# A change to a kernel

A Trainium2 kernel in raw Bass. Each change is traced through the code before it is run; then its result is given, and at the end why.

## The reference

~~~python
import numpy as np
import jax
import jax.numpy as jnp
def _softmax(x, axis=-1):
    return jax.nn.softmax(x, axis=axis)
def _gelu(x):
    return jax.nn.gelu(x, approximate=True)
def _silu(x):
    return jax.nn.silu(x)
def _sigmoid(x):
    return jax.nn.sigmoid(x)
def _layernorm(x, axis=-1, eps=1e-05):
    m = jnp.mean(x, axis=axis, keepdims=True)
    v = jnp.var(x, axis=axis, keepdims=True)
    return (x - m) / jnp.sqrt(v + eps)
def _scatter_add(tgt, idx, src, axis=0):
    return tgt.at[idx].add(src)
def _segment_sum(src, seg, n):
    return jax.ops.segment_sum(src, seg, n)
kernel_name = 'mk_adaln_d1_jaxref_r8_40161d'
def setup_inputs(seed: int=0):
    np.random.seed(seed)
    _w = jnp.asarray
    def _L0_attn_setup():
        import jax, jax.numpy as jnp
        import numpy as np
        B, L, E, H = (4, 128, 128, 16)
        D = E // H
        SPARSITY = 0.4
        NEG_INF = jnp.float32(-1e+30)
        key = jax.random.key(seed)
        ks = jax.random.split(key, 8)
        s = 0.02
        return {'hidden_states': jax.random.normal(ks[0], (B, L, E), jnp.float32), 'qkv_w': jax.random.normal(ks[1], (3 * E, E), jnp.float32) * s, 'qkv_b': jax.random.normal(ks[2], (3 * E,), jnp.float32) * s, 'r_w1': jax.random.normal(ks[3], (E // 4, E), jnp.float32) * s, 'r_b1': jax.random.normal(ks[4], (E // 4,), jnp.float32) * s, 'r_w2': jax.random.normal(ks[5], (H, E // 4), jnp.float32) * s, 'r_b2': jax.random.normal(ks[6], (H,), jnp.float32) * s}
    _L0_attn_in = _L0_attn_setup()
    def _L0_ffn_setup():
        import jax, jax.numpy as jnp
        import numpy as np
        B, T, D, E = (4, 128, 128, 8)
        HD = 4 * D
        key = jax.random.key(seed)
        k1, k2, k3, k4 = jax.random.split(key, 4)
        std = 0.5 * D ** (-0.5)
        bound = 3.0 ** 0.5 * std
        x = jax.random.normal(k1, (B, T, D), dtype=jnp.float32)
        router_w = jax.random.normal(k2, (E, D), dtype=jnp.float32) * 0.02
        expert_fc = jax.random.uniform(k3, (E, D, HD), dtype=jnp.float32, minval=-bound, maxval=bound)
        expert_proj = jax.random.normal(k4, (E, D, HD), dtype=jnp.float32) * 0.02
        return {'x': x, 'router_w': router_w, 'expert_fc': expert_fc, 'expert_proj': expert_proj}
    _L0_ffn_in = _L0_ffn_setup()
    _L0_c = _w((lambda *s: np.random.randn(*s).astype(np.float32) * 0.05)(1, 128))
    _L0_wmod = _w((lambda *s: np.random.randn(*s).astype(np.float32) * 0.05)(128, 6 * 128) * 128 ** (-0.5))
    _d = {'L0_attn_hidden_states': _L0_attn_in['hidden_states'], 'L0_attn_qkv_w': _L0_attn_in['qkv_w'], 'L0_attn_qkv_b': _L0_attn_in['qkv_b'], 'L0_attn_r_w1': _L0_attn_in['r_w1'], 'L0_attn_r_b1': _L0_attn_in['r_b1'], 'L0_attn_r_w2': _L0_attn_in['r_w2'], 'L0_attn_r_b2': _L0_attn_in['r_b2'], 'L0_ffn_router_w': _L0_ffn_in['router_w'], 'L0_ffn_expert_fc': _L0_ffn_in['expert_fc'], 'L0_ffn_expert_proj': _L0_ffn_in['expert_proj'], 'L0_c': _L0_c, 'L0_wmod': _L0_wmod}
    _x0 = _d['L0_attn_hidden_states']
    _d['L0_attn_hidden_states'] = jax.random.normal(jax.random.fold_in(jax.random.key(seed), 1), (1, 2048, 128), dtype=_x0.dtype)
    del _x0
    return _d
def reference(L0_attn_hidden_states, L0_attn_qkv_w, L0_attn_qkv_b, L0_attn_r_w1, L0_attn_r_b1, L0_attn_r_w2, L0_attn_r_b2, L0_ffn_router_w, L0_ffn_expert_fc, L0_ffn_expert_proj, L0_c, L0_wmod):
    def _L0_attn_ref(hidden_states, qkv_w, qkv_b, r_w1, r_b1, r_w2, r_b2):
        import jax, jax.numpy as jnp
        import numpy as np
        B, L, E, H = (4, 128, 128, 16)
        D = E // H
        SPARSITY = 0.4
        NEG_INF = jnp.float32(-1e+30)
        bsz, tgt_len, embed_dim = hidden_states.shape
        qkv = (hidden_states @ qkv_w.T + qkv_b).reshape(bsz, tgt_len, 3, H, D)
        qkv = jnp.transpose(qkv, (2, 0, 3, 1, 4))
        q, k, v = (qkv[0], qkv[1], qkv[2])
        h1 = jax.nn.relu(hidden_states @ r_w1.T + r_b1)
        routing_logits = jax.nn.sigmoid(h1 @ r_w2.T + r_b2)
        routing_scores = jax.nn.sigmoid(routing_logits)
        attn = jnp.einsum('bhqd,bhkd->bhqk', q, k) / jnp.sqrt(jnp.float32(D))
        k_keep = max(1, int(tgt_len * SPARSITY))
        rs_t = jnp.transpose(routing_scores, (0, 2, 1))
        _, top_idx = jax.lax.top_k(rs_t, k_keep)
        keep = jnp.zeros((bsz, H, tgt_len), dtype=bool)
        keep = keep.at[jnp.arange(bsz)[:, None, None], jnp.arange(H)[None, :, None], top_idx].set(True)
        sparse = jnp.where(keep[:, :, None, :], attn, NEG_INF)
        w = jax.nn.softmax(sparse.astype(jnp.float32), axis=-1).astype(q.dtype)
        out = jnp.einsum('bhqk,bhkd->bhqd', w, v)
        out = jnp.transpose(out, (0, 2, 1, 3)).reshape(bsz, tgt_len, embed_dim)
        return out
    def _L0_ffn_ref(x, router_w, expert_fc, expert_proj):
        import jax, jax.numpy as jnp
        import numpy as np
        B, T, D, E = (4, 128, 128, 8)
        HD = 4 * D
        logits = jnp.einsum('btd,ed->bte', x, router_w)
        probs = jax.nn.softmax(logits, axis=-1)
        expert_ids = jnp.argmax(probs, axis=-1)
        mask = jax.nn.one_hot(expert_ids, E, dtype=x.dtype)
        h = jnp.einsum('btd,edh->ebth', x, expert_fc)
        h = jnp.square(jax.nn.relu(h))
        out_e = jnp.einsum('ebth,edh->ebtd', h, expert_proj)
        output = jnp.einsum('ebtd,bte->btd', out_e, mask)
        return output
    x = L0_attn_hidden_states
    mod = (_silu(L0_c) @ L0_wmod).reshape(L0_c.shape[0], 6, 1, -1)
    sa, ca, ga, sb, cb, gb = (mod[:, 0], mod[:, 1], mod[:, 2], mod[:, 3], mod[:, 4], mod[:, 5])
    ga = (2 * (ga >= 0) - 1) * jnp.maximum(jnp.abs(ga), 0.25)
    gb = (2 * (gb >= 0) - 1) * jnp.maximum(jnp.abs(gb), 0.25)
    h = _layernorm(x, axis=-1) * (1 + ca) + sa
    x = x + ga * _L0_attn_ref(h, L0_attn_qkv_w, L0_attn_qkv_b, L0_attn_r_w1, L0_attn_r_b1, L0_attn_r_w2, L0_attn_r_b2)
    h = _layernorm(x, axis=-1) * (1 + cb) + sb
    x = x + gb * _L0_ffn_ref(h, L0_ffn_router_w, L0_ffn_expert_fc, L0_ffn_expert_proj)
    return x
_drawn_inputs = setup_inputs
def setup_inputs(seed=0):
    import zlib
    import numpy as np
    out = dict(_drawn_inputs(seed))
    spreads = {}
    factors = {'L0_attn_qkv_w': 8.0,
     'L0_attn_qkv_b': 8.0,
     'L0_attn_r_w1': 8.0,
     'L0_attn_r_b1': 8.0,
     'L0_attn_r_w2': 8.0}
    for name, (base, spread) in spreads.items():
        noise = np.random.default_rng([zlib.crc32(name.encode()), seed]).standard_normal(out[name].shape)
        drawn = base * np.exp(spread * noise) if base else spread * noise
        out[name] = jnp.asarray(drawn.astype(out[name].dtype))
    for name, factor in factors.items():
        out[name] = (out[name] * factor).astype(out[name].dtype)
    return out
~~~

## The kernel

This version passes the check below. Parts that the changes do not touch are left out, as marked.

~~~python
import itertools
from contextlib import ExitStack
import concourse.bass as bass
from concourse import mybir
P = 128
F32 = mybir.dt.float32
BF16 = mybir.dt.bfloat16
FP16 = mybir.dt.float16
I32 = mybir.dt.int32
U32 = mybir.dt.uint32
ALU = mybir.AluOpType
ACT = mybir.ActivationFunctionType
AX = mybir.AxisListType
L = 2048
E = 128
H = 16
D = E // H
KEEP = int(L * 0.4)
NT = L // P
NP = H // 2
RH = E // 4
EPS = 1e-5
REM = KEEP - 6 * P
GAP = P - REM
BLOCKS = 7
SHARED = 3
STEPS = 13
EVEN_ORDER = [0, 1, 2, 4, 5, 6, 3]
ODD_ORDER = [3, 0, 1, 2, 4, 5, 6]
STEP_BLOCK = EVEN_ORDER + ODD_ORDER[1:]
NOT_KEPT = 1023.0
PARTS = 3
KROWS = 6 * D
SROWS = KROWS + PARTS
SUNITS = 64
TURNED = [4, 5, 6, 0, 1, 2]
STEP_COLUMN = [TURNED.index(x) for x in EVEN_ORDER[:6]] + [6] + [7 + TURNED.index(x) for x in ODD_ORDER[1:]]
SCORE_COLS = [[(3 * P, 6 * P + REM), (0, 3 * P)], [(10 * P, 13 * P), (6 * P + GAP, 10 * P)]]
LEAD = 46
UNITS = list(range(SUNITS))
for after, kind in ((60, "turn_k"), (54, "turn_m_even"), (22, "turn_m_odd"), (9, "index"), (5, "turn_o")):
    UNITS.insert(after + 1, kind)
RING = 3
NE = 8
HD = 4 * E
SLOT_TILES = NT + NE
assert len(UNITS) % RING == 0
ROUNDS = 11
CHUNKS = 8
CT = L // CHUNKS
# ... lines 51 to 84 left out
def has(i, step):
    return not isinstance(i, int) or 0 <= i + step < NP
def product(engine, factor, i):
    return factor * i if isinstance(i, int) else engine.snap(factor * i)
def build(nc, x, w_q, w_kv, b_q, b_kv, w_r1, b_r1, w_r2, b_r2, c_col, wmod, w_route, w_fc, w_proj, const, out):
    _, at = constants()
    NCONST = const.shape[1]
    q_parts_dram = nc.dram_tensor("q_parts_dram", (H, PARTS, D, L), BF16, kind="Internal").ap()
    kv_dram = nc.dram_tensor("kv_dram", (L * H, 2 * D), F32, kind="Internal").ap()
    slots_dram = nc.dram_tensor("slots_dram", (SLOT_TILES * P, E), F32, kind="Internal").ap()
    y_dram = nc.dram_tensor("y_dram", (SLOT_TILES * P, E), F32, kind="Internal").ap()
    with ExitStack() as ctx:
        def sb(name, shape, dt=F32):
            return ctx.enter_context(nc.sbuf_tensor(name, shape, dt))
        def ps(name, shape, dt=F32):
            return ctx.enter_context(nc.psum_tensor(name, shape, dt))
        def sem(name):
            return ctx.enter_context(nc.semaphore(name))
        X = sb("X", [P, NT, E])
        C = sb("C", [P, NCONST])
        WQ = sb("WQ", [P, E])
        WKV = sb("WKV", [P, 2 * E])
# ... lines 107 to 109 left out
        WMOD = sb("WMOD", [P, 6 * E])
        BQ = sb("BQ", [P, 1])
        BKV = sb("BKV", [P, 2 * E])
# ... lines 113 to 127 left out
        XN = sb("XN", [P, NT, E])
        HT = sb("HT", [P, SLOT_TILES * P])
        H1 = sb("H1", [P, 512])
        R0 = sb("R0", [P, CT])
        R = sb("R", [P, CT])
        QBUF = sb("QBUF", [P, 3 * L + PARTS * L // 2])
        QF = QBUF[:, 0:L]
        QR = QBUF[:, L:3 * L].rearrange("p (a l) -> p a l", a=2)
        QP = QBUF[:, 3 * L:].bitcast(BF16).rearrange("p (a l) -> p a l", a=PARTS)
        WE = QBUF[:, 0:NE * 2 * HD].rearrange("p (n c) -> p n c", n=NE)
        KV = sb("KV", [P, NT, 2 * E])
# ... lines 139 to 144 left out
        GT = sb("GT", [P, CT])
        EQ = sb("EQ", [P, CT])
# ... lines 147 to 152 left out
        ABUF = sb("ABUF", [P, 2 * L])
        rP = sb("rP", [P, NT])
        rA = sb("rA", [P, NT])
        BP = sb("BP", [P, 2, 2, NT * BLOCKS], FP16)
# ... lines 157 to 160 left out
        G = sb("G", [P, 2, STEPS, 2 * D])
        KR = sb("KR", [P, 2, 2, STEPS, D])
        KS = sb("KS", [P, 2, STEPS, 64], BF16)
        RS = sb("RS", [P, 2, P], BF16)
        VS = sb("VS", [P, 2, STEPS, 32])
        KTM = sb("KTM", [P, 2, STEPS * P], BF16)
        KTE = sb("KTE", [P, 2, STEPS * P], BF16)
        QSM = sb("QSM", [P, 2, L], BF16)
        QSE = sb("QSE", [P, 2, L], BF16)
        identb = sb("identb", [P, P], BF16)
        MXU = sb("MXU", [P, 2, SUNITS])
        NM = sb("NM", [P, 3, 2 * NT])
        SM = sb("SM", [P, 2, PARTS, NT], BF16)
        MT = sb("MT", [PARTS * NT, 2, P], BF16)
        PR = sb("PR", [P, 2, L])
# ... lines 176 to 179 left out
        OS = sb("OS", [P, 512])
        REC = sb("REC", [P, 4, 4, 2])
        AT = sb("AT", [P, NT, E])
# ... lines 183 to 187 left out
        WROUTE = sb("WROUTE", [P, NE])
# ... lines 189 to 191 left out
        LM = sb("LM", [P, 4, NT])
        LE = KTM[:, 0, 0:2 * 6 * P].bitcast(F32).rearrange("p (a c) -> p a c", a=6)
        OH = sb("OH", [P, NE, NT])
        OHB = sb("OHB", [P, NE * NT], BF16)
        TOT = sb("TOT", [P, NE, NT])
        CUM = sb("CUM", [P, 1 + NE * NT])
        EN = sb("EN", [P, 6, NE])
        ENI = sb("ENI", [P, 2, NE], I32)
        SLB = sb("SLB", [P, NE, NT])
        SLC = sb("SLC", [P, NE, NT])
        slotF = sb("slotF", [P, NT])
        slot = sb("slot", [P, NT], I32)
        TE = KTM[:, 1, 0:2 * SLOT_TILES * NE].bitcast(F32).rearrange("p (s e) -> p s e", e=NE)
        TEF = sb("TEF", [P, SLOT_TILES])
        TEI = sb("TEI", [P, SLOT_TILES], I32)
# ... lines 207 to 209 left out
        WB = QSM[:, :, :].bitcast(F32)
        RELU = QSE[:, :, :].bitcast(F32)
        RL, R2 = RELU[:, 0, :].rearrange("p (a c) -> p a c", a=2), RELU[:, 1, :].rearrange("p (a c) -> p a c", a=2)
        WFC, WPROJ = WB[:, :, 0:HD], WB[:, :, HD:]
        YG = XN[:, :, :]
        HS = KV[:, :, :].rearrange("p t c -> p (t c)")[:, 0:SLOT_TILES * P].rearrange("p (t e) -> p t e", e=E)
        H2T = AT[:, :, :].rearrange("p t e -> p (t e)")
        YS = PR[:, :, :].rearrange("p a c -> p (a c)")[:, 0:SLOT_TILES * P].rearrange("p (t e) -> p t e", e=E)
        ST = ps("ST", [P, 2, 1024])
        SC = ps("SC", [P, RING, 512])
        OP = ps("OP", [P, 512])
        MP, MI = SC[:, 1, :], SC[:, 2, :]
        def bank(pos):
            return SC[:, pos % RING, :]
        def bank16(pos):
            return SC[:, pos % RING, :].bitcast(BF16)
        def cc(name):
            a, b = at[name]
            return C[:, a:b]
        ident, same_head, before = cc("ident"), cc("same_head"), cc("before")
# ... lines 230 to 271 left out
        v_ready = sem("v_ready")
# ... lines 273 to 303 left out
        exp_done = sem("exp_done")
        pv_done = sem("pv_done")
        o_copied = sem("o_copied")
# ... lines 307 to 349 left out
        LEAD_UNITS = list(range(36)) + ["turn_m_even"] + list(range(36, LEAD))
        KT1_POS = len(LEAD_UNITS) % RING
        @block.sync
        def _(sp):
# ... lines 354 to 363 left out
            for part in range(PARTS):
                sp.dma_start(q_parts_dram[:, part, :, :], QP[:, part, :]).then_inc(qparts_out, 16)
            sp.wait_ge(kv_biased, NT // 2)
            sp.dma_start(kv_t, KV[:, :, :]).then_inc(kv_out, 16)
            sp.wait_ge(qparts_out, 16 * PARTS)
            sp.wait_ge(init_pool, 5)
            def load_q(dst, i, par, loaded):
                for e in range(2):
                    src = q_parts_dram[bass.ds(2 * i + e, 1), :, :, :].rearrange("h a d l -> (h a d) l")
                    for row, n in ((0, 3), (3, 2), (5, 1)):
                        sp.dma_start(dst[64 * e + D * row:64 * e + D * (row + n), par, :],
                                     src[0:D * n, :]).then_inc(loaded, 16)
            def m_rows(i, par, e):
                sp.wait_ge([mt_even, mt_odd][e], i + 1)
                dst = QSE[64 * e + KROWS:64 * e + SROWS, par, :].rearrange("a (t q) -> a t q", q=P)
                sp.dma_start(dst, MT[:, e, :]).then_inc([mrow_even, mrow_odd][e], 16)
            def feed(i, b):
                if has(i, 1):
                    if has(i, -1):
                        sp.wait_ge(st_filled, 2 * STEPS * i)
                    load_q(QSE, i + 1, 1 - b, [qse_even, qse_odd][1 - b])
                m_rows(i, b, 1)
                if has(i, 2):
                    sp.wait_ge(s_filled, SUNITS * (i + 1))
                    load_q(QSM, i + 2, b, [qsm_even, qsm_odd][b])
                if has(i, 1):
                    m_rows(i + 1, 1 - b, 0)
# ... lines 391 to 416 left out
        def _(pool):
# ... lines 418 to 421 left out
            pool.wait_ge(pool_step, next_step())
            nc.gpsimd.memset(VS[:, :, :, :], 0.0).then_inc(pool_step, 1)
            pool.wait_ge(pool_step, next_step())
            nc.gpsimd.memset(RS[:, :, :], 0.0).then_inc(init_pool, 1)
# ... lines 426 to 439 left out
            for b in range(2):
# ... lines 441 to 443 left out
                pool.wait_ge(pool_step, next_step())
                nc.gpsimd.memset(VS[:, b, 0:6, D:D + 1], 1.0).then_inc(pool_step, 1)
                pool.wait_ge(pool_step, next_step())
                nc.gpsimd.memset(VS[:, b, 7:13, 16 + D:16 + D + 1], 1.0).then_inc(pool_step, 1)
                pool.wait_ge(pool_step, next_step())
                nc.gpsimd.tensor_copy(VS[0:64, b, 6, D:D + 1], holds[0:64, :]).then_inc(pool_step, 1)
                pool.wait_ge(pool_step, next_step())
                nc.gpsimd.tensor_copy(VS[64:128, b, 6, 16 + D:16 + D + 1], holds[64:128, :]).then_inc(pool_step, 1)
                pool.wait_ge(pool_step, next_step())
            pool.wait_ge(w_in, 16 * 9)
            def add_bias(n):
                pool.wait_ge(kv_ready, n + 1)
                kv2 = KV[:, 2 * n:2 * n + 2, :]
                nc.gpsimd.tensor_tensor(kv2, kv2, BKV[:, :].rearrange("p (a c) -> p a c", a=1).to_broadcast([P, 2, 2 * E]),
                                        ALU.add).then_inc(kv_biased, 1)
# ... lines 459 to 468 left out
            def onehot(i, b):
                pool.wait_ge(idx_mm, i - 1)
                pool.wait_ge(prep_ready, i)
                pool.sem_inc(paced, 1)
                nc.gpsimd.tensor_copy(rP[:, :], rF[:, :, bass.ds(2 * i, 1)].rearrange("p t a -> p (t a)"))\
                    .then_inc(places_taken, 1)
                pool.wait_ge(places_taken, i - 1)
                pool.sem_inc(paced, 1)
                for t in range(NT):
                    last = nc.gpsimd.tensor_scalar(A1[:, b, 0, t, :], place16[:, :], rP[:, t:t + 1], None, ALU.is_equal)
                last.then_inc(onehot_ready, 1)
            def gathers(i, b):
                pool.wait_ge(idx_ready, i + 1)
                if has(i, -1):
                    pool.wait_ge(v_ready, i)
                    pool.sem_inc(paced, 1)
                for s in range(STEPS):
                    pool.indirect_dma_start(
                        G[:, b, s, :], None, kv_dram, bass.IndirectOffsetOnAxis(ap=idx[:, b, s:s + 1].bitcast(U32), axis=0),
                        bounds_check=L * H - 1, oob_is_err=False).then_inc(gathered, 16)
            def prep(i, b):
                pool.wait_ge(gathered, 16 * STEPS * (i + 1))
                pool.sem_inc(paced, 1)
                k = G[:, b, :, 0:D]
# ... lines 493 to 495 left out
                def rep(ap, n):
                    return ap.rearrange("p s (a d) -> p s a d", a=1).to_broadcast([P, STEPS, n, D])
                def stack(c, n):
                    return KS[:, b, :, D * c:D * (c + n)].rearrange("p s (a d) -> p s a d", a=n)
# ... lines 500 to 519 left out
            def prep_v(i, b):
                pool.wait_ge(prep_ready, i + 1)
                if has(i, -2):
                    pool.wait_ge(pv_done, STEPS * (i - 1))
                    pool.sem_inc(paced, 1)
                nc.gpsimd.tensor_copy(VS[:, b, 0:6, 0:D], G[:, b, 0:6, D:2 * D]).then_inc(v_step, 1)
                pool.wait_ge(v_step, 3 * i + 1)
                pool.sem_inc(paced, 1)
                nc.gpsimd.tensor_copy(VS[:, b, 7:13, 16:16 + D], G[:, b, 7:13, D:2 * D]).then_inc(v_step, 1)
                pool.wait_ge(v_step, 3 * i + 2)
                pool.sem_inc(paced, 1)
                nc.gpsimd.tensor_copy(VS[0:64, b, 6, 0:D], G[0:64, b, 6, D:2 * D]).then_inc(v_step, 1)
                pool.wait_ge(v_step, 3 * i + 3)
                pool.sem_inc(paced, 1)
                nc.gpsimd.tensor_copy(VS[64:128, b, 6, 16:16 + D], G[64:128, b, 6, D:2 * D])\
                    .then_inc(v_ready, 1)
            gathers(0, 0)
            prep(0, 0)
# ... lines 538 to 542 left out
            def prepare(i, b):
                gathers(i, b)
                prep(i, b)
                if has(i, 1):
                    onehot(i + 1, 1 - b)
                prep_v(i, b)
# ... lines 549 to 564 left out
            def take_fc(n, b):
                e = pool.value_load(TEI[0:1, bass.ds(n, 1)], min_val=0, max_val=NE - 1)
                if not isinstance(n, int):
                    pool.wait_ge(up_done, n - 1)
                    pool.sem_inc(paced, 1)
                nc.gpsimd.tensor_copy(WFC[:, b, :], WE[:, bass.ds(e, 1), 0:HD].rearrange("p a c -> p (a c)"))\
                    .then_inc(fc_ready, 1)
# ... lines 572 to 585 left out
        def _(act):
# ... lines 587 to 621 left out
            for n in range(NT // 2):
                act.wait_ge(kv_done, n + 1)
                nc.scalar.activation(KV[:, 2 * n:2 * n + 2, :].rearrange("p t c -> p (t c)"),
                                     [OP[:, :], MI][n % 2], ACT.Copy).then_inc(kv_ready, 1)
                if n == 2:
                    act.wait_ge(qpart_p, 1)
# ... lines 628 to 630 left out
            def copy_kt(i, b, pos):
                act.wait_ge(ktr_done, i + 1)
                nc.scalar.activation(KTM[64:128, b, 6 * P:13 * P], bank16(pos)[64:128, 0:7 * P], ACT.Copy)\
                    .then_inc(kt_odd, 1)
            def copy_o(i):
                act.wait_ge(pv_done, STEPS * (i + 1))
                if has(i, -1):
                    act.wait_ge(otr_done, i)
                nc.scalar.activation(OS[:, :], OP[:, :], ACT.Copy).then_inc(o_copied, 1)
            KT_STEP = UNITS.index("turn_k") * STEPS // len(UNITS)
            def take_columns(i, b):
                act.wait_ge(onehot_odd, i)
                act.wait_ge(idx_mm, i - 1)
                nc.scalar.activation(rA[:, :], rF[:, :, bass.ds(2 * i + 1, 1)].rearrange("p t a -> p (t a)"), ACT.Copy)\
                    .then_inc(rA_ready, 1)
                nc.scalar.activation(BP[:, b, :, :], B1[:, bass.ds(2 * i, 2), :, :].rearrange("p e t c -> p e (t c)"),
                                     ACT.Copy).then_inc(bp_ready, 1)
                act.wait_ge(rA_ready, i - 1)
            def distances(i, b, t):
                places = rA[:, t:t + 1] if has(i, -2) else rF[:, t, 2 * i + 1:2 * i + 2]
                nc.scalar.activation(apart[:, t, :], place16[:, :], ACT.Abs, scale=-1.0, bias=places)\
                    .then_inc(apart_ready, 1)
            def onehot_of_distances(i, b):
                act.wait_ge(apart_ready, NT * (i + 1))
                if has(i, -2):
                    act.wait_ge(idx_mm, i - 1)
                nc.scalar.activation(A1[:, b, 1, :, :], apart[:, :, :], ACT.Relu, scale=-1.0, bias=ones[:, 0:1])\
                    .then_inc(onehot_odd, 1)
# ... lines 659 to 672 left out
            def weights(i, b):
                steps_before, halves_before = product(act, STEPS, i), product(act, 2 * STEPS, i)
                for s in range(STEPS):
                    for half in range(2):
                        act.wait_ge(st_filled, halves_before + 2 * s + half + 1)
                        if has(i, -1) or s >= 2:
                            act.wait_ge(pv_done, steps_before + s - 1)
                        nc.scalar.activation(PR[:, (b + s) % 2, 1024 * half:1024 * half + 1024], ST[:, half, :], ACT.Exp,
                                             scale=float(D) ** -0.5).then_inc(exp_done, 1)
                    if s == 0 and has(i, -1):
                        copy_o(i - 1)
# ... lines 684 to 700 left out
            def turned2(g):
                act.wait_ge(xt2_done, g + 1)
                nc.scalar.activation(H2T[:, 512 * g:512 * g + 512], ST[:, g // 2, 512 * (g % 2):512 * (g % 2) + 512],
                                     ACT.Identity, bias=mod_col[:, 3:4], scale=one_cb[:, 0:1])\
                    .then_inc(h2_ready, 1)
# ... lines 706 to 720 left out
            def relu(n, b):
                act.wait_ge(up_done, n + 1)
                if not isinstance(n, int) or n >= 2:
                    act.wait_ge(sq_done, n - 1)
                nc.scalar.activation(RL[:, b, :], SC[:, b, :], ACT.Relu).then_inc(relu_done, 1)
            def y_out_of_psum(n, b):
                act.wait_ge(down_done, n + 1)
                nc.scalar.activation(YS[:, bass.ds(n, 1), :].rearrange("p a e -> p (a e)"), ST[:, b, 0:E], ACT.Copy)\
                    .then_inc(y_ready, 1)
# ... lines 730 to 739 left out
        def _(dve):
# ... lines 741 to 746 left out
            def statistics(g):
                dve.wait_ge(x_in[g], 16)
                for t in range(4 * g, 4 * g + 4):
                    v.bn_stats(stats[:, t, :], X[:, t, :]).then_inc(stats_ready, 1)
                for t in range(4 * g, 4 * g + 4):
                    dve.wait_ge(stats_ready, 8 * g + t - 4 * g + 1)
                    v.bn_aggr(mv[:, t, :], stats[:, t, :]).then_inc(stats_ready, 1)
            def normalize1(g):
                dve.wait_ge(std_ready, g + 1)
                v.reciprocal(rstd[:, 4 * g:4 * g + 4], std[:, 4 * g:4 * g + 4]).then_inc(dve_step, 1)
                dve.wait_ge(dve_step, next_step())
                for t in range(4 * g, 4 * g + 4):
                    v.tensor_scalar(XN[:, t, :], X[:, t, :], mv[:, t, 0:1], rstd[:, t:t + 1], ALU.subtract,
                                    ALU.mult).then_inc(xn_ready, 1)
# ... lines 761 to 771 left out
            dve.wait_ge(mod_done, 1)
            v.tensor_copy(mod_col[:, :], OP[:, 0:6]).then_inc(mod_ready, 1)
            dve.wait_ge(mod_ready, 1)
            v.tensor_scalar(one_ca[:, :], mod_col[:, 1:2], 1.0, None, ALU.add).then_inc(mod_ready, 1)
# ... lines 776 to 819 left out
            T = cand[:, ROUNDS, 0:1]
# ... lines 821 to 864 left out
            def index(i, b, pos):
                dve.wait_ge(idx_mm, i + 1)
                if has(i, -2):
                    dve.wait_ge(gathered, 16 * STEPS * (i - 1))
                v.scalar_tensor_tensor(idx[:, b, :], bank(pos)[:, 0:STEPS], float(H),
                                       row_add[:, bass.ds(STEPS * i, STEPS)],
                                       ALU.mult, ALU.add).then_inc(idx_ready, 1)
            def maximum(b, u, pos, units_before):
                e, half = u // 32, u % 2
                a, z = SCORE_COLS[e][half]
                dve.wait_ge(s_filled, units_before + u + 1)
                v.tensor_reduce(MXU[:, b, u:u + 1], bank(pos)[:, 0:z - a], AX.X, ALU.max)\
                    .then_inc(s_reduced, 1)
            def split_max(i, b, e):
                k = 5 * (2 * i + e)
                dve.wait_ge(s_reduced, SUNITS * i + 32 * (e + 1))
                v.tensor_reduce(NM[:, 0, 0:NT], MXU[:, b, 32 * e:32 * e + 32].rearrange("p (n two) -> p n two", two=2),
                                AX.X, ALU.max, negate=True).then_inc(m_chain, 1)
                dve.wait_ge(m_chain, k + 1)
                if has(i, -1):
                    dve.wait_ge([mtr_even, mtr_odd][e], i)
                for part in range(PARTS - 1):
                    v.tensor_copy(SM[:, e, part, :], NM[:, part, 0:NT]).then_inc(m_chain, 1)
                    dve.wait_ge(m_chain, k + 2 * part + 2)
                    v.tensor_tensor(NM[:, part + 1, 0:NT], NM[:, part, 0:NT], SM[:, e, part, :], ALU.subtract)\
                        .then_inc(m_chain, 1)
                    dve.wait_ge(m_chain, k + 2 * part + 3)
                v.tensor_copy(SM[:, e, 2, :], NM[:, 2, 0:NT]).then_inc([m_split_even, m_split_odd][e], 1)
            def copy_mt(i, e, pos):
                dve.wait_ge([mtr_even, mtr_odd][e], i + 1)
                if has(i, -1):
                    dve.wait_ge([mrow_even, mrow_odd][e], 16 * i)
                v.tensor_copy(MT[:, e, :], bank16(pos)[0:PARTS * NT, 0:P]).then_inc([mt_even, mt_odd][e], 1)
            def copy_kt(i, b, pos):
                dve.wait_ge(ktr_done, i + 1)
                v.tensor_copy(KTM[0:64, b, 0:7 * P], bank16(pos)[0:64, 0:7 * P]).then_inc(kt_even, 1)
            def copy_kte(i, b):
                dve.wait_ge(kt_odd, i + 1)
                dve.wait_ge(kt_even, i + 1)
                if has(i, -2):
                    dve.wait_ge(st_filled, 2 * STEPS * (i - 1))
                v.tensor_copy(KTE[:, b, :], KTM[:, b, :]).then_inc(kte_ready, 1)
            def normalize(i, pos):
                dve.wait_ge(otr_done, i + 1)
                t = bank(pos).rearrange("p (b g c) -> p b g c", b=4, g=4)
                if has(i, -1):
                    dve.wait_ge(o_norm, 2 * i)
                v.reciprocal(REC[:, :, :, :], t[:, :, :, D::16]).then_inc(rec_ready, 1)
                dve.wait_ge(rec_ready, i + 1)
                for e in range(2):
                    dst = AT[:, :, bass.ds(2 * D * i + D * e, D)].rearrange("p (g b) d -> p b g d", g=4)
                    v.tensor_tensor(dst, t[:, :, :, 16 * e:16 * e + D],
                                    REC[:, :, :, e:e + 1].to_broadcast([P, 4, 4, D]), ALU.mult)\
                        .then_inc(o_norm, 1)
            def onehot(i, b):
                for t in range(NT):
                    last = v.tensor_scalar(A1[:, b, 0, t, :], place16[:, :], rF[:, t, 2 * i:2 * i + 1], None,
                                           ALU.is_equal)
                last.then_inc(onehot_ready, 1)
            def columns(h0, h1):
                for h in range(h0, h1):
                    e = h % 2
                    v.tensor_tensor(B0[:, h, :, :], aF[:, :, h:h + 1].to_broadcast([P, NT, BLOCKS]),
                                    blocks[:, BLOCKS * e:BLOCKS * (e + 1)].rearrange("p (a n) -> p a n", a=1)
                                    .to_broadcast([P, NT, BLOCKS]), ALU.is_equal).then_inc(b_parts, 1)
                dve.wait_ge(b_parts, h1)
                last = v.tensor_tensor(B1[:, h0:h1, :, :], B0[:, h0:h1, :, :],
                                       token.rearrange("p (a t b) -> p a t b", a=1, b=1)
                                       .to_broadcast([P, h1 - h0, NT, BLOCKS]), ALU.mult)
                last.then_inc(onehot_ready, 1)
# ... lines 935 to 951 left out
            def pair(i, b):
                units = product(dve, SUNITS, i)
                last_pair = not has(i, 1)
                for pos, kind in enumerate(UNITS):
                    if kind == "turn_o":
                        if has(i, -1):
                            normalize(i - 1, pos)
                    elif kind == "index":
                        if has(i, 2):
                            index(i + 2, b, pos)
                    elif kind == "turn_m_odd":
                        copy_mt(i, 1, pos)
                        if not last_pair:
                            copy_kte(i + 1, 1 - b)
                    elif kind == "turn_m_even":
                        if not last_pair:
                            copy_mt(i + 1, 0, pos)
                    elif kind == "turn_k":
                        if has(i, 2):
                            copy_kt(i + 2, b, pos)
                    else:
                        u = LEAD + kind
                        if u < SUNITS:
                            maximum(b, u, pos, units)
                            if u == SUNITS - 1:
                                split_max(i, b, 1)
                        elif not last_pair:
                            maximum(1 - b, u - SUNITS, pos, units + SUNITS)
                            if u - SUNITS == 31:
                                split_max(i + 1, 1 - b, 0)
# ... lines 982 to 989 left out
            def residual_and_stats(g):
                dve.wait_ge(gated, g + 1)
                v.tensor_tensor(X2[:, 4 * g:4 * g + 4, :], GAT[:, 4 * g:4 * g + 4, :], X[:, 4 * g:4 * g + 4, :],
                                ALU.add).then_inc(x2_ready, 1)
                dve.wait_ge(x2_ready, g + 1)
                for t in range(4 * g, 4 * g + 4):
                    v.bn_stats(stats[:, t, :], X2[:, t, :]).then_inc(stats2_ready, 1)
                for t in range(4 * g, 4 * g + 4):
                    dve.wait_ge(stats2_ready, 8 * g + t - 4 * g + 1)
                    v.bn_aggr(mv[:, t, :], stats[:, t, :]).then_inc(stats2_ready, 1)
            def normalize2(g):
                dve.wait_ge(std2_ready, g + 1)
                v.reciprocal(rstd[:, 4 * g:4 * g + 4], std[:, 4 * g:4 * g + 4]).then_inc(tail_step, 1)
                dve.wait_ge(tail_step, next_tail())
                for t in range(4 * g, 4 * g + 4):
                    v.tensor_scalar(XN2[:, t, :], X2[:, t, :], mv[:, t, 0:1], rstd[:, t:t + 1], ALU.subtract,
                                    ALU.mult).then_inc(xn2_ready, 1)
# ... lines 1007 to 1012 left out
            def te(ap):
                return ap.rearrange("p (t e) -> p t e", e=NE)
            def bc(ap):
                return ap.rearrange("p (t a) -> p t a", a=1).to_broadcast([P, NT, NE])
            LG = OP[:, 0:NT * NE]
# ... lines 1018 to 1041 left out
            RANK = OP[:, 0:P]
            v.tensor_copy(TOT[:, :, :].rearrange("p e t -> p (e t)"), OP[:, P:2 * P]).then_inc(tail_step, 1)
            dve.wait_ge(tail_step, next_tail())
            v.tensor_tensor_scan(CUM[:, 1:], ones[:, 0:NE * NT], TOT[:, :, :].rearrange("p e t -> p (e t)"), 0.0,
# ... lines 1046 to 1088 left out
            def expert_of(n):
                return dve.value_load(TEI[0:1, bass.ds(n, 1)], min_val=0, max_val=NE - 1)
            def take_proj(n, b, e):
                if not isinstance(n, int) or n >= 2:
                    dve.wait_ge(down_done, n - 1)
                v.tensor_copy(WPROJ[:, b, :], WE[:, bass.ds(e, 1), HD:].rearrange("p a c -> p (a c)"))\
                    .then_inc(proj_ready, 1)
            def square(n, b):
                dve.wait_ge(relu_done, n + 1)
                if not isinstance(n, int) or n >= 2:
                    dve.wait_ge(down_done, n - 1)
                v.tensor_tensor(R2[:, b, :], RL[:, b, :], RL[:, b, :], ALU.mult).then_inc(sq_done, 1)
# ... lines 1101 to 1118 left out
        def _(pe):
# ... lines 1120 to 1122 left out
            for c in range(6):
                last = mm(OP[:, c:c + 1], WMOD[:, P * c:P * c + P], silu[:, :], start=True, stop=True)
            for a, c in ((0, 2), (1, 5)):
                last = mm(OP[:, P + P * a:2 * P + P * a], silu_b[:, :], WMOD[:, P * c:P * c + P], start=True, stop=True)
            last.then_inc(mod_done, 1)
            for g in range(4):
# ... lines 1129 to 1134 left out
            for j in range(4):
                pe.wait_ge(ht_ready, j + 1)
                last = mm(SC[32 * j:32 * j + RH, 0, :], WR1[:, :], HT[:, 512 * j:512 * j + 512], start=True, stop=True)
            last.then_inc(h1_done, 1)
            pe.wait_ge(wr2_in, 8)
            pe.wait_ge(h1_ready, 1)
            mm(SC[:, 1, 0:CT], WR2[:, 0, :], H1[:, 0:CT], start=True, stop=False)
            mm(SC[:, 1, 0:CT], WR2[:, 1, :], H1[:, CT:2 * CT], start=False, stop=True).then_inc(logit_done, 1)
            pe.wait_ge(gate_ready, 1)
            def q_chunk(g):
                mm(ST[:, g // 2, 512 * (g % 2):512 * (g % 2) + 512], WQ[:, :], HT[:, 512 * g:512 * g + 512],
                   start=True, stop=True).then_inc(q_done, 1)
            def kv(n):
                if n >= 2:
                    pe.wait_ge(kv_ready, n - 1)
                to = [OP[:, :], MI][n % 2]
                for t in range(2):
                    last = mm(to[:, 2 * E * t:2 * E * t + 2 * E], HT[:, P * (2 * n + t):P * (2 * n + t) + P], WKV[:, :],
                              start=True, stop=True)
                last.then_inc(kv_done, 1)
            pe.wait_ge(score0, 2)
            for r in range(ROUNDS):
                pe.wait_ge(search_dve, 3 * (r + 1))
                mm(SC[:, r % 2, 0:3], same_head, cnt[:, r, :], start=True, stop=True).then_inc(search_pe, 1)
                if r < 4:
                    q_chunk(r)
                else:
                    kv(r - 4)
            pe.wait_ge(sel_pe, 2)
            mm(MP[:, 0:2], before, tot[:, :], start=True, stop=True)
            mm(MP[:, 2:4], same_head, tot[:, :], start=True, stop=True).then_inc(pos_done, 1)
            kv(NT // 2 - 1)
            pe.wait_ge(pos_ready, 1)
# ... lines 1168 to 1170 left out
            def index_mm(i, b, pos):
                pe.wait_ge(onehot_ready, i + 3 if has(i, -1) else 2)
                pe.wait_ge(onehot_odd, i + 1)
                if has(i, -2):
                    pe.wait_ge(bp_ready, i - 1)
                for e in range(2):
                    for t in range(NT):
                        cols = BP[:, b, e, BLOCKS * t:BLOCKS * (t + 1)] if has(i, -2) else B1[:, 2 * i + e, t, :]
                        last = mm(bank(pos)[:, 6 * e:6 * e + BLOCKS], A1[:, b, e, t, :], cols,
                                  start=(e == 0 and t == 0), stop=(e == 1 and t == NT - 1), skip_group_check=True)
                last.then_inc(idx_mm, 1)
            def turn_k(i, b, pos):
                pe.wait_ge(prep_ready, i + 1)
                pe.sem_inc(turning, 1)
                for s in range(STEPS):
                    col = STEP_COLUMN[s]
                    if s <= 6:
                        o = bank16(pos)[0:64, P * col:P * col + P]
                        last = nc.tensor.transpose(o, RS[:, b, 0:64] if s == 6 else KS[:, b, s, :], identb[:, :])
                    if s >= 6:
                        o = bank16(pos)[64:128, P * (col - 6):P * (col - 6) + P]
                        last = nc.tensor.transpose(o, RS[:, b, 64:128] if s == 6 else KS[:, b, s, :], identb[:, :])
                last.then_inc(ktr_done, 1)
            def turn_m(i, e, pos):
                pe.wait_ge([m_split_even, m_split_odd][e], i + 1)
                pe.sem_inc(turning, 1)
                nc.tensor.transpose(bank16(pos)[0:PARTS * NT, 0:P], SM[:, e, :, :].rearrange("p a t -> p (a t)"),
                                    identb[:, :]).then_inc([mtr_even, mtr_odd][e], 1)
            def turn_o(i, pos):
                pe.wait_ge(o_copied, i + 1)
                for q in range(4):
                    last = nc.tensor.transpose(bank(pos)[:, P * q:P * q + P], OS[:, P * q:P * q + P], ident)
                last.then_inc(otr_done, 1)
            def score_tile(i, b, u, pos):
                e, qt, half = u // 32, u % 32 // 2, u % 2
                a, z = SCORE_COLS[e][half]
                mm(bank(pos)[:, 0:z - a], QSM[:, b, P * qt:P * qt + P], KTM[:, b, a:z],
                   start=True, stop=True).then_inc(s_filled, 1)
            def free_bank(i, pos, units):
                while True:
                    pos -= RING
                    if pos < 0:
                        i, pos, units = i - 1, pos + len(UNITS), units - SUNITS
                    kind = UNITS[pos]
                    if isinstance(i, int) and i < 0:
                        pe.wait_ge(s_reduced, LEAD - len(UNITS) + pos + 1)
                    elif done(i, kind) or (kind == "turn_o" and not has(i, -1)):
                        continue
                    elif kind == "turn_o":
                        pe.wait_ge(o_norm, 2 * i)
                    elif kind == "index":
                        pe.wait_ge(idx_ready, i + 3)
                    elif kind == "turn_k":
                        pe.wait_ge(kt_odd, i + 3)
                        pe.wait_ge(kt_even, i + 3)
                    elif kind == "turn_m_odd":
                        pe.wait_ge(mt_odd, i + 1)
                    elif kind == "turn_m_even":
                        pe.wait_ge(mt_even, i + 2)
                    else:
                        pe.wait_ge(s_reduced, units + LEAD + kind + 1)
                    return
            def scores(i, b, s, c, halves_before):
                half = c // 2
                n = halves_before + 2 * s + half
                if (has(i, -1) or s >= 1) and c % 2 == 0:
                    pe.wait_ge(exp_done, n - 1)
                col = STEP_COLUMN[s]
                rows = 64 + KROWS if s < 6 else P
                last = mm(ST[:, half, 512 * (c % 2):512 * (c % 2) + 512], KTE[0:rows, b, P * col:P * col + P],
                          QSE[0:rows, b, 512 * c:512 * c + 512], start=True, stop=True)
                if c % 2:
                    last.then_inc(st_filled, 1)
            def weigh_v(i, b, s, halves_before):
                pe.wait_ge(exp_done, halves_before + 2 * s + 2)
                if s == 0:
                    pe.wait_ge(v_ready, i + 1)
                    if has(i, -1):
                        pe.wait_ge(o_copied, i)
                for g in range(4):
                    last = mm(OP[32 * g:32 * g + 32, :], VS[:, b, s, :], PR[:, (b + s) % 2, 512 * g:512 * g + 512],
                              start=(s == 0), stop=(s == STEPS - 1))
                last.then_inc(pv_done, 1)
            def done(i, kind):
                if kind in ("index", "turn_k"):
                    return not has(i, 2)
                if kind == "turn_m_odd" or kind == "turn_o":
                    return False
                return not has(i, 1) and (kind == "turn_m_even" or LEAD + kind >= SUNITS)
            def unit(i, b, pos, units):
                kind = UNITS[pos]
                last_pair = not has(i, 1)
                if done(i, kind):
                    return
                free_bank(i, pos, units)
                if kind == "turn_o":
                    if has(i, -1):
                        turn_o(i - 1, pos)
                elif kind == "index":
                    if has(i, 2):
                        index_mm(i + 2, b, pos)
                elif kind == "turn_k":
                    if has(i, 2):
                        turn_k(i + 2, b, pos)
                elif kind == "turn_m_odd":
                    turn_m(i, 1, pos)
                elif kind == "turn_m_even":
                    if not last_pair:
                        turn_m(i + 1, 0, pos)
                else:
                    u = LEAD + kind
                    if u < SUNITS:
                        score_tile(i, b, u, pos)
                    elif not last_pair:
                        if u == SUNITS:
                            pe.wait_ge([qsm_even, qsm_odd][1 - b], 48 * (i + b) + 96)
                            pe.wait_ge(kt_odd, i + 2)
                            pe.wait_ge(kt_even, i + 2)
                        score_tile(i + 1, 1 - b, u - SUNITS, pos)
# ... lines 1290 to 1292 left out
            pe.wait_ge(kv_ready, NT // 2)
            pe.wait_ge(init_dve, 1)
            turn_k(0, 0, 2)
            pe.wait_ge(kt_odd, 1)
            pe.wait_ge(kt_even, 1)
            pe.wait_ge(idx_ready, 2)
            pe.wait_ge(qsm_even, 16 * 6)
            for n, kind in enumerate(LEAD_UNITS):
                if n >= RING:
                    before_it = LEAD_UNITS[n - RING]
                    if before_it == "turn_m_even":
                        pe.wait_ge(mt_even, 1)
                    else:
                        pe.wait_ge(s_reduced, before_it + 1)
                if kind == "turn_m_even":
                    turn_m(0, 0, n)
                else:
                    score_tile(0, 0, kind, n)
            pe.wait_ge(s_reduced, LEAD)
            turn_k(1, 1, KT1_POS)
            pe.wait_ge(kt_odd, 2)
            pe.wait_ge(kt_even, 2)
            def pair(i, b):
                units, halves_before = product(pe, SUNITS, i), product(pe, 2 * STEPS, i)
                pe.wait_ge(kte_ready, i + 1)
                pe.wait_ge([qse_even, qse_odd][b], 48 * (i - b) + 96)
                pe.wait_ge(mrow_even, 16 * (i + 1))
                if not has(i, -1):
                    pe.wait_ge(init_dve, 1)
                at_unit = 0
                for s in range(STEPS):
                    if s == 6:
                        pe.wait_ge(mrow_odd, 16 * (i + 1))
                    pieces = [("scores", c) for c in range(4)] + ([("weigh", s - 1)] if s else [])
                    upto = len(UNITS) * (s + 1) // STEPS
                    n_units = upto - at_unit
                    for n, (piece, arg) in enumerate(pieces):
                        if piece == "scores":
                            scores(i, b, s, arg, halves_before)
                        else:
                            weigh_v(i, b, arg, halves_before)
                        stop = upto if n == len(pieces) - 1 else at_unit + 1
                        while at_unit < stop:
                            unit(i, b, at_unit, units)
                            at_unit += 1
                weigh_v(i, b, STEPS - 1, halves_before)
            pair(0, 0)
            with pe.Fori(1, NP - 4, 2) as i:
                pair(i, 1)
                pair(i + 1, 0)
            for i in range(NP - 3, NP):
                pair(i, i % 2)
            pe.wait_ge(s_reduced, SUNITS * NP)
            pe.wait_ge(o_norm, 2 * (NP - 1))
            pe.wait_ge(mt_odd, NP)
            turn_o(NP - 1, 0)
            for g in range(4):
                for t in range(4 * g, 4 * g + 4):
                    pe.wait_ge(xn2_ready, t + 1)
                    c0 = 512 * (g % 2) + P * (t % 4)
                    last = nc.tensor.transpose(ST[:, g // 2, c0:c0 + P], XN2[:, t, :], ident)
                last.then_inc(xt2_done, 1)
            for t in range(NT):
                pe.wait_ge(h2_ready, t // 4 + 1)
                last = mm(OP[:, NE * t:NE * t + NE], H2T[:, P * t:P * t + P], WROUTE[:, :], start=True, stop=True)
            last.then_inc(route_done, 1)
            pe.wait_ge(oh_ready, 1)
            mm(OP[:, 0:P], lowerb[:, :], OHB[:, :], start=True, stop=True)
            mm(OP[:, P:2 * P], onesb[:, :], OHB[:, :], start=True, stop=True).then_inc(rank_done, 1)
            pe.wait_ge(slots_in, 16)
            for q in range((SLOT_TILES + 3) // 4):
                if q >= 2:
                    pe.wait_ge(hst_ready, q - 1)
                for t in range(4 * q, min(4 * q + 4, SLOT_TILES)):
                    c0 = P * (t % 4)
                    last = nc.tensor.transpose(ST[:, q % 2, c0:c0 + P], HS[:, t, :], ident)
                last.then_inc(hst_done, 1)
            pe.wait_ge(hst_ready, (SLOT_TILES + 3) // 4)
            def up(n, b):
                pe.wait_ge(fc_ready, n + 1)
                if not isinstance(n, int) or n >= 2:
                    pe.wait_ge(relu_done, n - 1)
                for c in range(4):
                    last = mm(SC[:, b, P * c:P * c + P], WFC[:, b, P * c:P * c + P], HT[:, bass.ds(n * P, P)],
                              start=True, stop=True)
                last.then_inc(up_done, 1)
            def down(n, b):
                pe.wait_ge(proj_ready, n + 1)
                pe.wait_ge(sq_done, n + 1)
                if not isinstance(n, int) or n >= 2:
                    pe.wait_ge(y_ready, n - 1)
                for c in range(4):
                    last = mm(ST[:, b, 0:E], R2[:, b, P * c:P * c + P], WPROJ[:, b, P * c:P * c + P],
                              start=(c == 0), stop=(c == 3))
                last.then_inc(down_done, 1)
# ... lines 1388 to 1397 left out
def kernel(**inputs):
# ... lines 1399 to 1405 left out
    arrays = {
# ... lines 1407 to 1410 left out
        "b_kv": np.tile(b[1:].transpose(1, 0, 2).reshape(1, 2 * E), (P, 1)),
        "w_r1": g["L0_attn_r_w1"].T,
        "b_r1": np.tile(g["L0_attn_r_b1"], 4).reshape(P, 1),
        "w_r2": np.tile(g["L0_attn_r_w2"].T, (4, 1)),
        "b_r2": np.tile(g["L0_attn_r_b2"], CHUNKS).reshape(P, 1),
# ... lines 1416 to 1425 left out
    args = [nc.dram_tensor(k, a.shape, mybir.dt.from_np(a.dtype), kind="ExternalInput").ap() for k, a in arrays.items()]
    args.append(nc.dram_tensor("out_0", (1, L, E), F32, kind="ExternalOutput").ap())
# ... lines 1428 to 1431 left out
~~~

## The check

Each version is built for the chip and then run in the instruction-level simulator with its race detector on. The run must end, and the outputs must be finite and agree with the reference within bounds. A version can fail by a data race, a semaphore race, a deadlock, NaN or inf, wrong values, a read of memory that it has not written, or a refusal by the build. The simulator fills memory that was never written with NaN and refuses most reads of bytes that still belong to an earlier tile.

## Change 1, to the kernel above

~~~diff
--- before.py
+++ after.py
@@ -1241,16 +1241,21 @@
                           QSE[0:rows, b, 512 * c:512 * c + 512], start=True, stop=True)
                 if c % 2:
                     last.then_inc(st_filled, 1)
-            def weigh_v(i, b, s, halves_before):
-                pe.wait_ge(exp_done, halves_before + 2 * s + 2)
-                if s == 0:
-                    pe.wait_ge(v_ready, i + 1)
-                    if has(i, -1):
-                        pe.wait_ge(o_copied, i)
+            def weigh_v(i, b, s, halves_before, part):
+                if part == 0:
+                    pe.wait_ge(exp_done, halves_before + 2 * s + 2)
+                    if s == 0:
+                        pe.wait_ge(v_ready, i + 1)
+                        if has(i, -1):
+                            pe.wait_ge(o_copied, i)
                 for g in range(4):
-                    last = mm(OP[32 * g:32 * g + 32, :], VS[:, b, s, :], PR[:, (b + s) % 2, 512 * g:512 * g + 512],
-                              start=(s == 0), stop=(s == STEPS - 1))
-                last.then_inc(pv_done, 1)
+                    c0 = 256 * part
+                    last = mm(OP[32 * g:32 * g + 32, c0:c0 + 256], VS[:, b, s, :],
+                              PR[:, (b + s) % 2, 512 * g + c0:512 * g + c0 + 256], start=(s == 0 and part == 0),
+                              stop=(s == STEPS - 1 and part == 1),
+                              skip_group_check=True)
+                if part == 1:
+                    last.then_inc(pv_done, 1)
             def done(i, kind):
                 if kind in ("index", "turn_k"):
                     return not has(i, 2)
@@ -1323,19 +1328,17 @@
                 for s in range(STEPS):
                     if s == 6:
                         pe.wait_ge(mrow_odd, 16 * (i + 1))
-                    pieces = [("scores", c) for c in range(4)] + ([("weigh", s - 1)] if s else [])
-                    upto = len(UNITS) * (s + 1) // STEPS
-                    n_units = upto - at_unit
+                    pieces = [("scores", c) for c in range(4)] + [("weigh", part) for part in range(2)]
                     for n, (piece, arg) in enumerate(pieces):
                         if piece == "scores":
                             scores(i, b, s, arg, halves_before)
-                        else:
-                            weigh_v(i, b, arg, halves_before)
-                        stop = upto if n == len(pieces) - 1 else at_unit + 1
-                        while at_unit < stop:
+                        elif s > 0:
+                            weigh_v(i, b, s - 1, halves_before, arg)
+                        while at_unit * STEPS * len(pieces) < len(UNITS) * (s * len(pieces) + n + 1):
                             unit(i, b, at_unit, units)
                             at_unit += 1
-                weigh_v(i, b, STEPS - 1, halves_before)
+                for part in range(2):
+                    weigh_v(i, b, STEPS - 1, halves_before, part)
             pair(0, 0)
             with pe.Fori(1, NP - 4, 2) as i:
                 pair(i, 1)
~~~

### Trace

1. The diff, hunk by hunk.
 - `weigh_v` gains `part`. It touches PSUM `OP` (one 2 KiB bank), SBUF `VS` and `PR`, and the semaphores `exp_done`, `v_ready`, `o_copied` and `pv_done`. Each of four 512-column matmuls becomes two of 256 columns, with `c0 = 256 * part`. `start` is set only at `s == 0 and part == 0`, and `skip_group_check=True` is added.
 - `pair` has six pieces per step: four scores and two weigh parts. Units are paced by `at_unit * STEPS * len(pieces) < len(UNITS) * (s * len(pieces) + n + 1)`. This moves the `SC` ring units relative to the scores and weigh pieces.
 - The tail of `pair` calls both parts for step 12.

2. Shapes and indices. For g=3, part=1 the source is `PR[:, par, 1792:2048]` and the output `OP[96:128, 256:512]`. The union over g and part is the old footprint, with column c of quadrant g still coming from query 512g+c. Each output is 1 KiB per partition inside one bank. The operands keep the dtypes and partitions of the old call, and `mm` already accepts `skip_group_check` in `index_mm`.

3. Written bits: does the missing `start` on part 1 of step 0 add to the previous pair's sums?
 - The Trainium skill's PSUM page says that a start matmul clears the bits of the whole 2 KiB bank over the quadrants it writes, and that a later matmul without start overwrites where the bit is clear.
 - At s=0, part 0, the matmul for g clears bits for all 512 columns of quadrant g and sets columns 0-255. Part 1 then finds columns 256-511 clear and overwrites them. From s=1 both halves accumulate.
 - The opposite mistake, a start on part 1, would have wiped part 0's bits and lost its step-0 sum. The flag `start=(s == 0 and part == 0)` avoids it.
 - Units between the parts write `SC` and scores write `ST`, so no other start hits `OP`. All four g of part 0 precede part 1 in PE order, and matmuls complete in program order.

4. Group stop: columns 0-255 never see `stop=True`. The flag has no effect on hardware. In this same kernel `index_mm` leaves columns 0-5 without a stop, skips the group check, and is read by `index`. The reader here, `copy_o`, waits `pv_done`, so the sums are complete when it runs.

5. Waits for part 1. Part 0 waits `exp_done` at `halves_before + 2 * s + 2`, which covers both halves of `PR` for that step. Part 1 follows on the same queue, so the wait still holds. `v_ready` and `o_copied` at s=0 also precede both parts. For pair 3, step 0, part 0 waits `o_copied >= 3`, meaning pair 2's `OP` has been copied before the clear.

6. Releases. `pv_done` is raised once per step on part 1's g=3 matmul. Since PE matmuls finish in order, part 0's reads of `PR` and `VS` are done by then. The count is 13 per pair, so `pv_done >= STEPS * (i + 1)` in `copy_o` and `STEPS * (i - 1)` in `prep_v` keep their meaning. The exponential of step s waits `pv_done` s-1 past the pair's base, covering both parts of step s-2, the last user of that `PR` half.

7. Unit positions. The insertions give turn_o at 6, index at 11, turn_m_odd at 25, turn_m_even at 58 and turn_k at 65, with 69 units in all.
 - Step 0: 69·k/78 for k=1..6 is 0.88, 1.77, 2.65, 3.54, 4.42, 5.31, so units 0..5 are issued (previously 0..4). The skipped weigh pieces still advance units.
 - Middle, step 6: it begins with ceil(69·36/78)=32 units done and ends with ceil(69·42/78)=38 done.
 - Step 12: 64 units precede it; after c=0 the count is 65, c=1 66, c=2 67, c=3 68, part 0 69. At k=78 the bound is exactly 69, so none is lost or added.

8. Deadlock at turn_o: can it now wait on something PE has yet to issue? Unit 6 comes at k=7 (6.19, so 7 done), after `scores(1, c=0)`. It waits `o_copied >= i`. Scalar issues `copy_o(i-1)` after both step-0 exponentials, whose scores were all issued in step 0, and after `pv_done` 13·i, supplied by pair i-1's tail. Its `otr_done` need is turn_o of the pair before that. Everything required is already behind it in PE order.

9. Deadlock at index: unit 11 comes at k=13 (11.5), after `scores(2, c=0)`; formerly it came after `scores(2, c=1)`. It needs `onehot_odd` and `bp_ready` from Scalar. Where `weights` does that work is partly left out (the lines after `copy_o(i - 1)`). That region follows both exponentials of its step, so work in step 2 would need scores c=2 and c=3 of step 2, issued after the unit in both versions. Any placement that let the old order run is therefore at step 1 or earlier, and the one-piece shift adds no cycle there.

10. Deadlock at turn_k: unit 65 moves to after `scores(12, c=1)`, and unit 68 waits `kt_odd` and `kt_even` through `free_bank` (65+3).
 - `KT_STEP` is 65*13//69 = 12, so Scalar's copy belongs to step 12, with its exact line left out.
 - If it follows the step-12 exponentials, it needs all four scores of step 12. Unit 68 is issued after weigh part 0, hence after c=3.
 - Unit 68 now stands before weigh(11) part 1, so `pv_done` for step 11 is pending. The step-12 exponentials wait only for `pv_done` 13i+11, i.e. steps 0..10. No circle forms. Unit 68's other feeder, Vector's `copy_kt`, waits only `ktr_done`.
 - `turn_k` also waits `prep_ready >= i + 3`. The pool's `gathers` needs `v_ready` from `prep_v(i+1)`, gated by pv_done 13·i from the preceding pair. Its own `prep` lines are partly left out, but no printed wait there calls for weigh work of step 11.

11. Max rows. `mrow_odd` is waited at the start of step 6, with 32 units already issued. Unit 25 is among them, as are kinds up to 17 that feed `split_max(i, b, 1)`. `copy_mt` and the SP transfer then proceed without needing PE. Unit 58 needs the even split triggered at unit 52 (kind 49), also earlier in order.

12. Ring reuse. `free_bank` waits by unit position, not by step, so moving a unit earlier never weakens the wait for position-3. Vector walks `UNITS` in the same order. QSM reloads wait `s_filled`, QSE and KTE reuse waits `st_filled`, and both are counted on unmoved orderings. No waiter infers completion of a unit from a step number alone in the printed lines.

13. Dynamic loop. `at_unit`, `s` and `n` are Python integers in every traced body. The expression in the `exp_done` wait is the old one. `n_units` and `upto` disappear with no other user, and `len(pieces)` is 6 in every step, including step 0. All `weigh_v` callers pass the fifth argument.

14. Weighing. Nothing found fails. The riskiest access is part 1 at step 0, a no-start write onto the previous pair's columns 256-511. It is closed by part 0's bank-wide clear per quadrant and PE order, with `o_copied` waited first. The remaining doubt lies in Scalar's unseen step placement around units 11 and 65. The forecast is that the version passes.

Verdict before the run: it passes the check (chance of passing: 90 in 100).

### Result

The version passed the check.

## Why change 1 passed

A near version produced NaN or inf:

~~~text
NonfiniteError: REC has 8 nonfinite elements, 0.048828125%
~~~

From that version to this one:

~~~diff
--- before.py
+++ after.py
@@ -1252,5 +1252,6 @@
                     c0 = 256 * part
                     last = mm(OP[32 * g:32 * g + 32, c0:c0 + 256], VS[:, b, s, :],
-                              PR[:, (b + s) % 2, 512 * g + c0:512 * g + c0 + 256], start=(s == 0), stop=(s == STEPS - 1),
+                              PR[:, (b + s) % 2, 512 * g + c0:512 * g + c0 + 256], start=(s == 0 and part == 0),
+                              stop=(s == STEPS - 1 and part == 1),
                               skip_group_check=True)
                 if part == 1:
~~~

The likeliest break is part 1 of step 0. It writes `OP` columns 256-511, which still hold the previous pair's sums. `start=(s == 0 and part == 0)` keeps it right.

The Trainium skill's PSUM page says a starting matmul clears the written bits of its whole 2 KiB bank over the quadrants it writes, and that a later one overwrites where the bit is clear. Part 0 for each `g` clears quadrant g's 512 columns and sets columns 0-255, so part 1 overwrites its own half. From step 1 both halves add. The wait `pe.wait_ge(o_copied, i)` has already protected the old sums.

The near version had `start=(s == 0)` on both parts. Part 1's start cleared part 0's bits, so in step 1 part 0 overwrote instead of adding, and step 0's share was lost in columns 0-255. Both the softmax numerators and denominators stand in `OP`. The denominators reach `v.reciprocal(REC[:, :, :, :], t[:, :, :, D::16])`, which writes the `REC` that the message names.

How a lost block makes a denominator's reciprocal nonfinite is not shown.

The trace in hindsight. The forecast was right. Step 3 decided it, and it named the near version's fault in advance: a start on part 1 "would have wiped part 0's bits and lost its step-0 sum". It predicted lost sums and did not name `REC`.



Recounted: unit positions 6, 11, 25, 58 and 65; 69 units issued after step 12's part 0; `KT_STEP` 12.

Steps 9 and 10 rested partly on left-out lines of `weights`, and step 10 also on left-out lines of `prep`. The pass settles their doubts about units 11 and 65 for the simulator. It also settles that columns 0-255 without a stop are accepted there. It settles nothing about the chip.

To carry over. When one accumulating matmul is split by columns inside a PSUM bank and its pieces alternate step by step, check that per quadrant only the first piece of the first step carries `start`, because a second start clears the written bits of the piece before it, which is still accumulating.
